# A change to a kernel

A Trainium2 kernel in raw Bass. Each change is traced through the code before it is run; then its result is given, and at the end why.

## The inputs

The reference program's inputs, by name, type and shape:

~~~text
x: float32 [16, 1024, 128]
adj: int32 [16, 1024, 1024]
L0_gnn_kernel_1: float32 [128, 256]
L0_gnn_bias_1: float32 [256]
L0_gnn_gamma_1: float32 [256]
L0_gnn_beta_1: float32 [256]
L0_gnn_kernel_2: float32 [256, 128]
L0_gnn_bias_2: float32 [128]
L0_gnn_gamma_2: float32 [128]
L0_gnn_beta_2: float32 [128]
L1_gnn_W: float32 [128, 128]
L1_gnn_a: float32 [256]
L2_gnn_a_0: float32 [128, 1]
L2_gnn_a_1: float32 [128, 1]
L2_gnn_a_2: float32 [128, 1]
L2_gnn_a_3: float32 [128, 1]
L3_gnn_W: float32 [128, 128]
L3_gnn_a: float32 [256, 1]
~~~

## The kernel

This version passes the check below. Parts that the changes do not touch are left out, as marked.

~~~python
import numpy as np
import concourse.bass as bass
from concourse import mybir
from contextlib import ExitStack
def gnn_stack_kernel(nc, x_in, adj, k1, b1, g1, be1, k2, b2, g2, be2,
                     w_l1, a_l1, a2_0, a2_1, a2_2, a2_3, w_l3, a_l3, out):
    fp32, i32 = mybir.dt.float32, mybir.dt.int32
    fp16, bf16, u8 = mybir.dt.float16, mybir.dt.bfloat16, mybir.dt.uint8
    ALU = mybir.AluOpType
    ACT = mybir.ActivationFunctionType
    AXX = mybir.AxisListType.X
    P = 128
    B, N, D = x_in.shape
    T = N // P
# ... lines 15 to 18 left out
    NT = B * T
    LN_EPS, BN_EPS, SLOPE = 1e-5, 1e-3, 0.2
# ... lines 21 to 28 left out
    with ctx:
# ... lines 30 to 41 left out
        ident = sb("ident", [P, P])
        ones = sb("ones", [P, P])
        k1_sb = sb("k1_sb", [P, C0])
        k2_sb = sb("k2_sb", [P, O2, P])
        b1_sb, g1_sb, be1_sb = sb("b1_sb", [P, O2]), sb("g1_sb", [P, O2]), sb("be1_sb", [P, O2])
        b2_sb, g2_sb, be2_sb = sb("b2_sb", [P, 1]), sb("g2_sb", [P, 1]), sb("be2_sb", [P, 1])
        mhalf = sb("mhalf", [P, T])
        ident_bf = sb("ident_bf", [P, P], bf16)
        k1T = sb("k1T", [P, O2, P])
        deg_all, sq_all = sb("deg_all", [P, NT]), sb("sq_all", [P, NT])
        rdeg_all = sb("rdeg_all", [P, NT])
        g_acc = sb("g_acc", [P, P + 1])
        k12, c_rep = sb("k12", [P, P]), sb("c_rep", [P, P])
        mean1, rstd_1, scale1, shift1 = (sb(n, [P, O2]) for n in ("mean1", "rstd_1", "scale1", "shift1"))
        stats_2 = sb("stats_2", [P, B * CH, 6])
        r_top = sb("r_top", [P, B])
        rec_top = sb("rec_top", [P, 3, T])
        spread = sb("spread", [P, O2])
        bound_B = sb("bound_B", [P, 1])
        norm_W = sb("norm_W", [P, 1])
        ps = ctx.enter_context(nc.psum_tensor("ps", [P, 8, HALF], fp32))
        weights_in = sem("weights_in")
        ident_zero, ident_ready = sem("ident_zero"), sem("ident_ready")
        wT_made, wT_kept, reps_made = sem("wT_made"), sem("wT_kept"), sem("reps_made")
        v_made, k1T_made = sem("v_made"), sem("k1T_made")
        store_ctx = ctx.enter_context(ExitStack())
        def pair(k):
            return ps[:, 2 * k:2 * k + 2, :].rearrange("p a b -> p (a b)")
        loads0 = [(k1_sb[:, :], k1), (k2_sb[:, :, :], k2.rearrange("(o p) d -> p o d", p=P)),
                  (b1_sb[:, :], b1.rearrange("(o p) -> p o", p=P)), (g1_sb[:, :], g1.rearrange("(o p) -> p o", p=P)),
                  (be1_sb[:, :], be1.rearrange("(o p) -> p o", p=P)),
                  (b2_sb[:, :], b2.rearrange("(p o) -> p o", o=1)), (g2_sb[:, :], g2.rearrange("(p o) -> p o", o=1)),
                  (be2_sb[:, :], be2.rearrange("(p o) -> p o", o=1))]
        with nc.allow_non_contiguous_dma("small weight vectors"), nc.Block() as block:
            @block.sync
            def _(sp):
                for dst, src in loads0:
                    sp.dma_start(dst, src).then_inc(weights_in, 16)
            @block.gpsimd
            def _(pool):
                pool.memset(ident[:, :], 0.0).then_inc(ident_zero, 1)
                pool.memset(mhalf[:, :], -0.5)
                pool.wait_ge(ident_zero, 1)
                pool.affine_select(out=ident[:, :], in_=ident[:, :], compare_op=ALU.not_equal, fill=1.0,
                                   base=0, pattern=[[-1, P]], channel_multiplier=1).then_inc(ident_ready, 1)
            @block.tensor
            def _(pe):
                pe.wait_ge(weights_in, 16 * len(loads0))
                pe.wait_ge(ident_ready, 1)
                for o in range(O2):
                    last = nc.tensor.transpose(ps[:, o, 0:P], k1_sb[:, o * P:o * P + P], ident[:, :])
                last.then_inc(k1T_made, 1)
            @block.vector
            def _(dve):
                dve.memset(ones[:, :], 1.0)
                dve.wait_ge(ident_ready, 1)
                nc.vector.tensor_copy(ident_bf[:, :], ident[:, :])
                dve.wait_ge(k1T_made, 1)
                for o in range(O2):
                    nc.vector.tensor_copy(k1T[:, o, :], ps[:, o, 0:P])
        whT_dram = nc.dram_tensor("whT_scratch", (B, P, N), fp32).ap()
        maskT_dram = nc.dram_tensor("maskT_scratch", (B, P, T, N), bf16).ap()
        pTf_dram = nc.dram_tensor("pTf_scratch", (B, P, N), fp32).ap()
        NT = B * T
        RSCALE = 1024.0
        ROW_MAX = 6e4
        X0W = 2 * P + 1
        GW = P + 1
        maskT = sb("maskT", [P, B, T, N], u8, store_ctx)
        NA = 4
        with ExitStack() as a_ctx:
            def sba(name, shape, dt=fp32):
                return sb(name, shape, dt, a_ctx)
            adj_r = sba("adj_r", [P, NA, N], i32)
            adj_b = sba("adj_b", [P, 2, T, N], bf16)
            xa = sba("xa", [P, T, P])
            x0 = sba("x0", [P, 2, T, X0W], fp16)
# ... lines 119 to 134 stand in the diff
                def _(sp):
                    def graph(b, first):
                        if not first:
                            sp.wait_ge(a_h, b)
                        sp.dma_start(xa[:, :, :], x_v[b]).then_inc(a_x_in, 16)
                        for r in range(T):
                            if not (first and r < NA):
                                sp.wait_ge(a_adj_used, b * T + r - NA + 1)
                            sp.dma_start(adj_r[:, r % NA, :], adj[b, r * P:r * P + P, :]).then_inc(a_adj_in[r % NA], 16)
                    graph(0, True)
                    with sp.Fori(1, B) as b:
                        graph(b, False)
                @block.gpsimd
                def _(pool):
                    with pool.Fori(0, B) as b:
                        pool.wait_ge(a_var, b + 1)
                        pool.tensor_tensor(rs_a[:, :], rs_a[:, :], mhalf[:, :], ALU.pow).then_inc(a_rstd, 1)
                @block.vector
                def _(dve):
                    def head(b, par, c):
                        if c == 0:
                            dve.wait_ge(a_x_in, b * 16 + 16)
                            for t in range(T):
                                nc.vector.bn_stats(st_a[:, t, :], xa[:, t, :])
                            dve.drain()
                            for t in range(T):
# ... lines 161 to 207 stand in the diff
                        head(0, 0, c)
                    graph(0, 0, True, False)
                    with dve.Fori(0, B // 2 - 1) as k:
                        graph(k * 2 + 1, 1, False, False)
# ... lines 212 to 246 stand in the diff
                                pe.wait_ge(a_kept, n - 1)
                            for r in range(T):
# ... lines 249 to 272 stand in the diff
            eg, cov, m_row = sbm("eg", [P, GW]), sbm("cov", [P, P]), sbm("m_row", [1, P])
            z, sk2, shr = sbm("z", [P, C0]), sbm("sk2", [P, O2, P]), sbm("shr", [P, O2, P])
            var_1, inv_var = sbm("var_1", [P, O2]), sbm("inv_var", [P, O2])
            (m_eg, m_row_made, m_row_kept, m_mm, m_cov, m_u, m_z, m_var_made, m_var, m_rstd, m_scaled, m_k12) = (stage_sem(n) for n in (
                "m_eg", "m_row_made", "m_row_kept", "m_mm", "m_cov", "m_u", "m_z", "m_var_made", "m_var", "m_rstd", "m_scaled", "m_k12"))
            with nc.Block() as block:
                @block.gpsimd
                def _(pool):
                    pool.wait_ge(m_var, 1)
                    pool.tensor_tensor(rstd_1[:, :], var_1[:, :], mhalf[:, 0:O2], ALU.pow).then_inc(m_rstd, 1)
                @block.tensor
                def _(pe):
                    pe.wait_ge(m_eg, 1)
                    nc.tensor.transpose(ps[0:1, 0, 0:P], eg[:, P:GW], ident[:, :]).then_inc(m_row_made, 1)
                    pe.wait_ge(m_row_kept, 1)
                    nc.tensor.matmul(ps[:, 1, 0:P], m_row[0:1, :], m_row[0:1, :], start=True, stop=True).then_inc(m_mm, 1)
                    pe.wait_ge(m_cov, 1)
                    nc.tensor.matmul(ps[:, 2, 0:C0], cov[:, :], k1_sb[:, :], start=True, stop=True).then_inc(m_u, 1)
                    pe.wait_ge(m_z, 1)
                    for o in range(O2):
                        nc.tensor.matmul(ps[:, 3, o:o + 1], z[:, o * P:o * P + P], ones[:, 0:1], start=True, stop=True)
                        last = nc.tensor.matmul(ps[:, 3, O2 + o:O2 + o + 1], k1_sb[:, o * P:o * P + P], eg[:, P:GW],
                                                start=True, stop=True)
                    last.then_inc(m_var_made, 1)
                    pe.wait_ge(m_scaled, 1)
                    for o in range(O2):
                        nc.tensor.matmul(ps[:, 4, 0:P], k1T[:, o, :], sk2[:, o, :], start=(o == 0), stop=(o == O2 - 1))
                    for o in range(O2):
                        last = nc.tensor.matmul(ps[:, 5, 0:P], shr[:, o, :], k2_sb[:, o, :], start=(o == 0), stop=(o == O2 - 1))
                    last.then_inc(m_k12, 1)
                @block.vector
                def _(dve):
                    nc.vector.tensor_scalar(eg[:, :], g_acc[:, :], 1.0 / (B * N), None, ALU.mult).then_inc(m_eg, 1)
                    dve.wait_ge(m_row_made, 1)
                    nc.vector.tensor_copy(m_row[:, :], ps[0:1, 0, 0:P]).then_inc(m_row_kept, 1)
                    dve.wait_ge(m_mm, 1)
                    nc.vector.tensor_tensor(cov[:, :], eg[:, 0:P], ps[:, 1, 0:P], ALU.subtract).then_inc(m_cov, 1)
                    dve.wait_ge(m_u, 1)
                    nc.vector.tensor_tensor(z[:, :], k1_sb[:, :], ps[:, 2, 0:C0], ALU.mult).then_inc(m_z, 1)
                    dve.wait_ge(m_var_made, 1)
                    nc.vector.tensor_scalar(var_1[:, :], ps[:, 3, 0:O2], 0.0, BN_EPS, ALU.max, ALU.add).then_inc(m_var, 1)
                    nc.vector.tensor_copy(spread[:, :], ps[:, 3, O2:2 * O2])
                    dve.drain()
                    nc.vector.tensor_tensor(spread[:, :], spread[:, :], spread[:, :], ALU.mult)
                    nc.vector.reciprocal(inv_var[:, :], var_1[:, :])
                    dve.drain()
                    nc.vector.tensor_tensor(spread[:, :], spread[:, :], inv_var[:, :], ALU.mult)
                    nc.vector.tensor_tensor(mean1[:, :], b1_sb[:, :], ps[:, 3, O2:2 * O2], ALU.add)
                    dve.drain()
                    nc.vector.tensor_tensor(shift1[:, :], b1_sb[:, :], mean1[:, :], ALU.subtract)
                    dve.wait_ge(m_rstd, 1)
                    nc.vector.tensor_tensor(scale1[:, :], rstd_1[:, :], g1_sb[:, :], ALU.mult)
                    dve.drain()
                    nc.vector.tensor_tensor(shift1[:, :], shift1[:, :], scale1[:, :], ALU.mult)
                    dve.drain()
                    nc.vector.tensor_tensor(shift1[:, :], shift1[:, :], be1_sb[:, :], ALU.add)
                    dve.drain()
                    for o in range(O2):
                        nc.vector.tensor_scalar(sk2[:, o, :], k2_sb[:, o, :], scale1[:, o:o + 1], None, ALU.mult)
                        last = nc.vector.tensor_scalar(shr[:, o, :], ones[:, :], shift1[:, o:o + 1], None, ALU.mult)
                    last.then_inc(m_scaled, 1)
                    dve.wait_ge(m_k12, 1)
                    nc.vector.tensor_copy(k12[:, :], ps[:, 4, 0:P])
                    nc.vector.tensor_copy(c_rep[:, :], ps[:, 5, 0:P])
        with ExitStack() as b_ctx:
            def sbb(name, shape, dt=fp32):
                return sb(name, shape, dt, b_ctx)
            whT_b = sbb("whT_b", [P, 2, N])
            mask_b = sbb("mask_b", [P, 2, T, N], bf16)
            row = sbb("row", [P, T, P])
            rdg_b = sbb("rdg_b", [P, T])
            row_hi, row_lo = sbb("row_hi", [P, 2, T, P], fp16), sbb("row_lo", [P, 2, T, P], fp16)
            pT_b = sbb("pT_b", [P, 2, N])
            b_whT_in = [stage_sem(f"b_whT_in{k}") for k in range(2)]
            b_mask_out = [stage_sem(f"b_mask_out{k}") for k in range(2)]
            b_pT_out = [stage_sem(f"b_pT_out{k}") for k in range(2)]
# ... lines 349 to 354 left out
            with nc.Block() as block:
                @block.sync
                def _(sp):
                    def load(b, par, fresh):
                        if not fresh:
                            sp.wait_ge(b_row_made, b - 1)
                        sp.dma_start(whT_b[:, par, :], whT_dram[bass.ds(b, 1)].rearrange("a p n -> (a p) n")).then_inc(b_whT_in[par], 16)
                    def save(b, par):
                        sp.wait_ge(b_mask, (b + 1) * MC)
                        sp.dma_start(maskT_dram[bass.ds(b, 1)].rearrange("a p t n -> (a p) t n"), mask_b[:, par, :, :]).then_inc(b_mask_out[par], 16)
                        sp.wait_ge(b_pT, b + 1)
                        sp.dma_start(pTf_dram[bass.ds(b, 1)].rearrange("a p n -> (a p) n"), pT_b[:, par, :]).then_inc(b_pT_out[par], 16)
                    load(0, 0, True)
                    load(1, 1, True)
                    with sp.Fori(0, B // 2 - 1) as k:
# ... lines 370 to 378 left out
                def _(dve):
                    def graph(b, par, fresh):
                        dve.drain()
                        nc.vector.tensor_copy(rdg_b[:, :], rdeg_all[:, bass.ds(b * T, T)])
                        dve.wait_ge(b_row_made, b + 1)
                        nc.vector.tensor_tensor(row[:, :, :], psR.rearrange("p (t d) -> p t d", t=T),
                                                c_rep[:, :].unsqueeze(1).to_broadcast([P, T, P]), ALU.add)
                        dve.drain()
                        nc.vector.tensor_scalar(rdg_b[:, :], rdg_b[:, :], RSCALE, None, ALU.mult)
                        dve.drain()
                        nc.vector.tensor_tensor(row[:, :, :], row[:, :, :],
                                                rdg_b[:, :].unsqueeze(2).to_broadcast([P, T, P]), ALU.mult)
                        dve.drain()
                        nc.vector.tensor_reduce(r_top[:, bass.ds(b, 1)], row[:, :, :].rearrange("p t d -> p (t d)"), AXX, ALU.max,
                                                apply_absolute_value=True)
                        dve.drain()
                        nc.vector.tensor_scalar(row[:, :, :], row[:, :, :], ROW_MAX, -ROW_MAX, ALU.min, ALU.max).then_inc(b_row, 1)
                        dve.wait_ge(b_hi, b + 1)
                        nc.vector.tensor_tensor(row_lo[:, par, :, :], row[:, :, :], row_hi[:, par, :, :], ALU.subtract).then_inc(b_lo, 1)
                    def stats(b, par):
                        dve.wait_ge(b_pT, b + 1)
                        for c in range(CH):
                            last = nc.vector.bn_stats(stats_2[:, bass.ds(b * CH + c, 1), :].rearrange("p a s -> p (a s)"),
                                                      pT_b[:, par, c * HALF:(c + 1) * HALF])
                        last.then_inc(b_stats, 1)
                    graph(0, 0, True)
                    graph(1, 1, True)
                    with dve.Fori(0, B // 2 - 1) as k:
                        for par in range(2):
                            stats(k * 2 + par, par)
                            graph(k * 2 + 2 + par, par, False)
# ... lines 410 to 412 left out
                def _(act):
                    def widen(b, par, m):
                        nc.scalar.copy(mask_b[:, par, m * TC:(m + 1) * TC, :],
                                       maskT[:, bass.ds(b, 1), m * TC:(m + 1) * TC, :].rearrange("p a t n -> p (a t) n")).then_inc(b_mask, 1)
                    def graph(b, par, k, fresh):
                        if not fresh:
                            act.wait_ge(b_mask_out[par], k * 16)
                            act.wait_ge(b_p_made, b - 1)
                        for m in range(MC // 2):
                            widen(b, par, m)
                        act.wait_ge(b_row, b + 1)
                        nc.scalar.copy(row_hi[:, par, :, :], row[:, :, :]).then_inc(b_hi, 1)
                        for m in range(MC // 2, MC):
                            widen(b, par, m)
                    def people(b, par, k, fresh):
# ... lines 428 to 431 left out
                        nc.scalar.activation(pT_b[:, par, :], psP[par], ACT.Identity, bias=b2_sb[:, 0:1],
                                             scale=1.0 / RSCALE).then_inc(b_pT, 1)
                    graph(0, 0, 0, True)
                    graph(1, 1, 0, True)
                    people(0, 0, 0, True)
                    graph(2, 0, 1, False)
                    people(1, 1, 0, True)
                    graph(3, 1, 1, False)
                    with act.Fori(1, B // 2 - 1) as k:
                        for par in range(2):
                            people(k * 2 + par, par, k, False)
                            graph(k * 2 + 2 + par, par, k + 1, False)
# ... lines 444 to 446 left out
                def _(pe):
# ... lines 448 to 473 left out
                    with pe.Fori(1, B // 2 - 1) as k:
# ... lines 475 to 491 left out
        with nc.allow_non_contiguous_dma("small weight vectors"), nc.Block() as block:
# ... lines 493 to 497 left out
            def _(pe):
                pe.wait_ge(weights_in, 16 * (len(loads0) + len(loads1)))
                nc.tensor.transpose(ps[:, 0, 0:P], w1_sb[:, :], ident[:, :])
                nc.tensor.transpose(ps[:, 1, 0:P], w3_sb[:, :], ident[:, :]).then_inc(wT_made, 1)
# ... lines 502 to 521 left out
        STEEP = 2.0 ** 64
# ... lines 523 to 526 left out
        with ExitStack() as c_ctx:
# ... lines 528 to 582 left out
                S["B", n] = csem(f"B_{n}")
            S["B", "ring"] = [csem(f"B_ring{k}") for k in range(4)]
# ... lines 585 to 591 left out
            with nc.Block() as block:
# ... lines 593 to 597 left out
                def _(pe):
                    nc.tensor.transpose(ps[0:1, 0, 0:P], a2_sb[:, 0:1], ident[:, :]).then_inc(c_arow_made, 1)
# ... lines 600 to 604 left out
                def _(dve):
# ... lines 606 to 617 left out
                    nc.vector.tensor_scalar(pen_id[:, :], ident[:, :], PEN, None, ALU.mult)
# ... lines 619 to 645 left out
                    nc.vector.tensor_tensor(sh_2[:, :], be2_sb[:, :], sh_2[:, :], ALU.subtract)
            with nc.Block() as block:
                @block.sync
                def _(sp):
                    def load_mask(x, ring_x, slots, used, b, j):
                        if not (isinstance(b, int) and b == 0 and j < slots):
                            sp.wait_ge(used, b * T + j - slots + 1)
                        sp.dma_start(ring_x[:, j % slots, :], maskT_dram[bass.ds(b, 1), :, j, :].rearrange("a p n -> (a p) n")) \
                            .then_inc(S[x, "ring"][j % slots], 16)
                    def load_q(b):
                        if not (isinstance(b, int) and b == 0):
                            sp.wait_ge(S["A", "qT_made"], b)
                        sp.dma_start(qT[:, :], pTf_dram[bass.ds(b, 1)].rearrange("a p n -> (a p) n")).then_inc(S["A", "q_in"], 16)
                    def run(i, hasC, hasB, hasA, next_q):
                        if hasA:
                            if not isinstance(i, int) or i > 0:
                                sp.wait_ge(S["A", "done"], i)
                            sp.dma_start(xA[:, :, :], x_v[bass.ds(i, 1)].rearrange("a p t d -> (a p) t d")).then_inc(S["A", "x_in"], 16)
# ... lines 664 to 675 left out
                        if hasC:
                            sp.wait_ge(S["C", "done"], i - 1)
                            sp.dma_start(out_v[bass.ds(i - 2, 1)].rearrange("a p t d -> (a p) t d"), xC[:, :, :]).then_inc(S["C", "out"], 16)
# ... lines 679 to 692 left out
                    with sp.Fori(2, B - 1) as i:
# ... lines 694 to 699 left out
                def _(pool):
# ... lines 701 to 712 left out
                    with pool.Fori(2, B) as i:
# ... lines 714 to 716 left out
                def _(dve):
# ... lines 718 to 734 left out
                    def normed(x, b, src, dst, relu):
                        dve.wait_ge(S[x, "rstd"], b + 1)
                        for t in range(T):
                            last = nc.vector.tensor_scalar(dst[:, t, 0:P], src[:, t, :], mv_c[x][:, t, 0:1], rs_c[x][:, t:t + 1],
                                                           ALU.subtract, ALU.mult)
                        if relu:
                            dve.drain()
                            last = nc.vector.tensor_scalar(dst[:, :, 0:P], dst[:, :, 0:P], 0.0, None, ALU.max)
                        last.then_inc(S[x, "h"], 1)
# ... lines 744 to 746 left out
                    def exponents(x, b, slot):
# ... lines 748 to 751 left out
                        nc.vector.tensor_scalar(te[:, :], cols[:, :, 0], top[:, 0:1], None, ALU.subtract)
# ... lines 753 to 767 left out
                    def low(x, b, k):
                        dve.wait_ge(S[x, "hi"], 2 * b + k + 1)
                        nc.vector.tensor_tensor(fac[x][:, k, :, PW:XW], prod[:, k, :, :], fac[x][:, k, :, 0:PW],
                                                ALU.subtract).then_inc(S[x, "fac"], 1)
# ... lines 772 to 776 left out
                    def make_neg(x, b, j):
                        dve.wait_ge(S[x, "pos"], b * T + j + 1)
                        nc.vector.tensor_tensor(masks[x][:, 1, j, :], ring[x][:, j % MR, :], masks[x][:, 0, j, :],
                                                ALU.subtract).then_inc(S[x, "mask"], 1)
# ... lines 781 to 784 left out
                    def quotients():
# ... lines 786 to 790 left out
                        nc.vector.reciprocal(rec[:, :], rec[:, :])
                        dve.drain()
                    def off_tile(b, j):
                        dve.wait_ge(S["B", "ring"][j % 4], (b * (T // 4) + j // 4 + 1) * 16)
                        nc.vector.tensor_scalar(off[:, j % 4, :], off[:, j % 4, :], 1.0, 0.0, ALU.subtract, ALU.min).then_inc(S["B", "off"], 1)
# ... lines 796 to 799 left out
                    def run(i, hasC, hasB, hasA):
# ... lines 801 to 815 left out
                        if hasB:
                            normed("B", i - 1, xB, hV, True)
# ... lines 818 to 826 left out
                        if hasA:
                            normed("A", i, xA, hN, False)
                        if hasC:
                            gather("C", i - 2, 4, 0)
                        if hasB:
                            dve.wait_ge(S["B", "hi"], i)
                            nc.vector.tensor_tensor(g_lo[:, :], hTB[:, :], g_hi[:, :], ALU.subtract)
                            dve.wait_ge(S["B", "ahi"], i)
                            nc.vector.tensor_tensor(ag_lo[:, :], ahB[:, :], ag_hi[:, :], ALU.subtract).then_inc(S["B", "lo"], 1)
# ... lines 836 to 894 left out
                        for c in range(T):
# ... lines 896 to 899 left out
                            if hasB:
                                dve.wait_ge(S["B", "tile"], (i - 1) * T + c + 1)
                                nc.vector.tensor_scalar(recB[:, c:c + 1], Q_SLOTS[c % 2][:, 0, P:PW], TINY, None, ALU.max)
                                dve.drain()
                                nc.vector.reciprocal(recB[:, c:c + 1], recB[:, c:c + 1])
# ... lines 905 to 918 left out
                        if hasB:
                            normed("C", i - 1, xC, hN, False)
# ... lines 921 to 948 left out
                    with dve.Fori(2, B) as i:
# ... lines 950 to 953 left out
                def _(act):
                    def up(x, b, c, q, before):
# ... lines 956 to 958 left out
                        elif before:
                            act.wait_ge(S[before[0], "agg"], (before[1] + 1) * T + c - 1)
                        nc.scalar.mul(up_part[:, c % 2, :], Q_SLOTS[q][:, 0, 0:XW], ex[x][:, 2, c:c + 1]).then_inc(S[x, "up"], 1)
                    def relu_hT(x, b, slot):
                        act.wait_ge(S[x, "hT_made"], b + 1)
                        nc.scalar.activation(hT[:, :], P_SLOTS[slot], ACT.Relu).then_inc(S[x, "hT"], 1)
# ... lines 965 to 969 left out
                    def indicate(x, b, j):
# ... lines 971 to 975 left out
                                act.wait_ge(S["B", "tile"], (b + 1) * T)
                        nc.scalar.activation(masks[x][:, 0, j, :], s_row[x][:, :], ACT.Relu, bias=steep_t[x][:, j:j + 1],
                                             scale=STEEP).then_inc(S[x, "ind"], 1)
# ... lines 979 to 984 left out
                    def score_exps(b, j):
# ... lines 986 to 988 left out
                        nc.scalar.activation(lk[:, j % 2, :], P_SLOTS[j % 2], ACT.Exp, scale=1.0 - SLOPE)
                        nc.scalar.activation(wts[:, j, :], P_SLOTS[j % 2], ACT.Exp, bias=shiftB[:, 0:1],
                                             scale=SLOPE).then_inc(S["B", "exps"], 1)
                    def run(i, hasC, hasB, hasA):
                        for c in range(T):
                            if hasC:
                                up("C", i - 2, c, c % 2, ("A", i - 1) if hasB and hasA or not isinstance(i, int) or i == B else ("C", i - 3))
                            if c == 3 and hasB:
# ... lines 997 to 1000 left out
                                nc.scalar.mul(ahB[:, :], hTB[:, :], a2_use[:, 0:1]).then_inc(S["B", "ah"], 1)
# ... lines 1002 to 1060 left out
                    with act.Fori(2, B) as i:
# ... lines 1062 to 1065 left out
                def _(pe):
# ... lines 1067 to 1082 left out
                    def turn_h(x, b, src, slot, used):
                        take(free_p, slot, S[x, used], b + 1)
                        pe.wait_ge(S[x, "h"], b + 1)
                        for t in range(T):
                            last = nc.tensor.transpose(P_SLOTS[slot][:, t * P:t * P + P], src[:, t, 0:P], ident[:, :])
# ... lines 1088 to 1138 left out
                        last.then_inc(S["B", "tile"], 1)
                    def run(i, hasC, hasB, hasA):
                        for c in range(T):
                            if hasC:
                                attend("C", i - 2, c, c % 2)
                            if c == 1 and hasA:
                                take(free_p, 1, S["A", "x1"], i + 1)
                                pe.wait_ge(S["A", "q"], i + 1)
                                for t in range(T):
                                    last = nc.tensor.transpose(P_SLOTS[1][:, t * P:t * P + P], qT[:, t * P:t * P + P], ident[:, :])
# ... lines 1149 to 1184 left out
                    with pe.Fori(2, B) as i:
# ... lines 1186 to 1198 left out
        with nc.Block() as block:
            @block.vector
            def _(dve):
                nc.vector.tensor_tensor(apart[:, :], sq_all[:, :], deg_all[:, :], ALU.subtract)
# ... lines 1203 to 1255 left out
        def any_norm_dve(dve, count):
# ... lines 1257 to 1264 left out
            for t in range(T):
                nc.vector.tensor_scalar(cen[:, t, :], xg[:, t, :], lmv[:, t, 0:1], lrs[:, t:t + 1], ALU.subtract, ALU.mult)
            dve.drain()
            nc.vector.tensor_scalar(hg[:, :, :], cen[:, :, :], 0.0, None, ALU.max).then_inc(h_ready, 1)
        with nc.allow_non_contiguous_dma("column blocks of adj"), nc.Block() as block:
            @block.sync
            def _(sp):
                with sp.If(sp.value_load(redo[0:1, 0:1]) != 0):
                    with sp.Fori(0, B) as b:
                        sp.wait_ge(y_saved, b * T * 16 + 16)
                        sp.dma_start(xg[:, :, :], x_v[b]).then_inc(x_loaded, 16)
                        with sp.Fori(0, T) as t:
                            n = b * T + t
                            sp.wait_ge(y_saved, n * 16 + 16)
                            sp.dma_start(adj_i[:, :].rearrange("p (t c) -> p t c", t=T),
                                         adj_cols[b, :, :, bass.ts(t, P)]).then_inc(adj_loaded, 16)
                            sp.wait_ge(w_ready, n + 1)
                            sp.dma_start(w_dram[b, bass.ts(t, P), :], pro[:, :]).then_inc(w_saved, 16)
# ... lines 1283 to 1288 left out
            def _(pool):
                with pool.If(pool.value_load(redo[0:1, 0:1]) != 0):
                    pool.memset(nmax[:, :], 0.0).then_inc(y_saved, 16)
                    with pool.Fori(0, B) as b:
# ... lines 1293 to 1296 left out
            def _(dve):
                with dve.If(dve.value_load(redo[0:1, 0:1]) != 0):
                    with dve.Fori(0, B) as b:
                        dve.wait_ge(x_loaded, b * 16 + 16)
                        any_norm_dve(dve, b + 1)
                        with dve.Fori(0, T) as t:
# ... lines 1303 to 1310 left out
                            nc.vector.tensor_scalar(sco[:, :], msk[:, :], 1.0, NEG_SOFT, ALU.subtract, ALU.mult)
# ... lines 1312 to 1316 left out
                            nc.vector.reciprocal(rinv[:, :], rsum[:, :])
# ... lines 1318 to 1324 left out
                            for o in range(O2):
                                last = nc.vector.bn_stats(stats1[:, o, bass.ds(n, 1), :].rearrange("p a s -> p (a s)"),
# ... lines 1327 to 1330 left out
            def _(act):
                with act.If(act.value_load(redo[0:1, 0:1]) != 0):
                    with act.Fori(0, B) as b:
                        with act.Fori(0, T) as t:
                            n = b * T + t
                            act.wait_ge(logits_ready, n + 1)
                            nc.scalar.activation(pro[:, :], sco[:, :], ACT.Exp, bias=nmax[:, 0:1],
                                                 accum_out=rsum[:, 0:1]).then_inc(exp_ready, 1)
# ... lines 1339 to 1344 left out
            def _(pe):
                with pe.If(pe.value_load(redo[0:1, 0:1]) != 0):
                    with pe.Fori(0, B) as b:
                        with pe.Fori(0, T) as t:
                            n = b * T + t
                            pe.wait_ge(adj_real, n + 1)
                            for r in range(T):
                                last = nc.tensor.transpose(pair(0)[:, r * P:r * P + P], tmp[:, r * P:r * P + P], ident[:, :])
                            last.then_inc(adjT_made, 1)
                            pe.wait_ge(w_ready, n + 1)
                            for r in range(T):
                                last = nc.tensor.transpose(pair(1)[:, r * P:r * P + P], pro[:, r * P:r * P + P], ident[:, :])
# ... lines 1357 to 1369 left out
        with nc.Block() as block:
            @block.sync
            def _(sp):
                with sp.If(sp.value_load(redo[0:1, 0:1]) != 0):
                    with sp.Fori(0, B) as b:
                        sp.wait_ge(pT_saved, b * 16 + 16)
                        sp.dma_start(w_all[:, :, :], w_dram[b].rearrange("(t p) r -> p t r", p=P)).then_inc(w_in, 16)
                        with sp.Fori(0, T) as t:
# ... lines 1378 to 1392 left out
            def _(dve):
                with dve.If(dve.value_load(redo[0:1, 0:1]) != 0):
# ... lines 1395 to 1400 left out
                    with dve.Fori(0, B) as b:
                        with dve.Fori(0, T) as t:
# ... lines 1403 to 1405 left out
                            for o in range(O2):
                                nc.vector.tensor_scalar(yn[:, o, :], yT[:, o, :], mv1[:, o, 0:1], sc1[:, o:o + 1],
                                                        ALU.subtract, ALU.mult)
# ... lines 1409 to 1416 left out
                        for c in range(CH):
                            last = nc.vector.bn_stats(stats2[:, bass.ds(b * CH + c, 1), :].rearrange("p a s -> p (a s)"),
# ... lines 1419 to 1423 left out
            def _(act):
                with act.If(act.value_load(redo[0:1, 0:1]) != 0):
                    with act.Fori(0, B) as b:
                        with act.Fori(0, T) as t:
                            n = b * T + t
                            act.wait_ge(rk_made, n + 2)
                            nc.scalar.copy(RK[:, bass.ds(t, 1), :].rearrange("p a d -> p (a d)"), ps[:, 0, 0:P]).then_inc(rk_ready, 1)
                act.end_ifs()
            @block.tensor
            def _(pe):
                with pe.If(pe.value_load(redo[0:1, 0:1]) != 0):
                    with pe.Fori(0, B) as b:
                        with pe.Fori(0, T) as t:
# ... lines 1437 to 1456 left out
        with nc.Block() as block:
            @block.sync
            def _(sp):
                with sp.If(sp.value_load(redo[0:1, 0:1]) != 0):
                    with sp.Fori(0, B) as b:
# ... lines 1462 to 1464 left out
                        for layer in range(LAYERS):
                            with sp.Fori(0, T) as t:
                                n = (b * LAYERS + layer) * T + t
                                sp.wait_ge(tile_done, n + 1)
                                sp.dma_start(adj_i[:, :], adj[b, bass.ts(t, P), :]).then_inc(row_loaded, 16)
# ... lines 1470 to 1474 left out
            def _(pool):
                with pool.If(pool.value_load(redo[0:1, 0:1]) != 0):
# ... lines 1477 to 1480 left out
                    with pool.Fori(0, B * LAYERS) as m:
# ... lines 1482 to 1484 left out
            def norm_dve(dve, count):
# ... lines 1486 to 1493 left out
                for t in range(T):
                    nc.vector.tensor_scalar(cen[:, t, :], xg[:, t, :], lmv[:, t, 0:1], lrs[:, t:t + 1],
                                            ALU.subtract, ALU.mult)
# ... lines 1497 to 1499 left out
            def _(dve):
                with dve.If(dve.value_load(redo[0:1, 0:1]) != 0):
# ... lines 1502 to 1506 left out
                    with dve.Fori(0, B) as b:
                        dve.drain()
                        dve.wait_ge(g_loaded, b * 32 + 32)
                        nc.vector.tensor_scalar(pT[:, :], pT[:, :], mv2[:, 0, 0:1], sc2[:, 0:1], ALU.subtract, ALU.mult)
# ... lines 1511 to 1514 left out
                        for layer in range(LAYERS):
# ... lines 1516 to 1520 left out
                            with dve.Fori(0, T) as t:
# ... lines 1522 to 1524 left out
                                if layer == 1:
                                    dve.memset(sco[:, :], 0.0)
                                    nc.vector.memset(msk[:, :], 0.0)
                                    nc.vector.tensor_copy(si[:, :], Sc[:, bass.ds(t, 1)]).then_inc(row_real, 1)
# ... lines 1529 to 1539 left out
                                else:
                                    nc.vector.tensor_copy(si[:, :], Sc[:, bass.ds(t, 1)])
# ... lines 1542 to 1550 left out
                                nc.vector.tensor_scalar(tmp[:, :], msk[:, :], 1.0, NEG_BIG, ALU.subtract, ALU.mult)
# ... lines 1552 to 1556 left out
                                nc.vector.reciprocal(rinv[:, :], rsum[:, :])
# ... lines 1558 to 1564 left out
                                xt = xg[:, bass.ds(t, 1), :].rearrange("p a d -> p (a d)")
# ... lines 1566 to 1578 left out
            def _(act):
                with act.If(act.value_load(redo[0:1, 0:1]) != 0):
                    with act.Fori(0, B) as b:
                        for layer in range(LAYERS):
# ... lines 1583 to 1593 left out
                            with act.Fori(0, T) as t:
                                n = m * T + t
                                if layer == 1:
                                    act.wait_ge(row_real, b * T + t + 1)
                                    for k in range(4):
                                        last = nc.scalar.mul(ah[:, k, :], hT[:, bass.ts(t, P)], a2_sb[:, k:k + 1])
# ... lines 1600 to 1606 left out
                                nc.scalar.activation(pro[:, :], sco[:, :], ACT.Exp, bias=nmax[:, 0:1],
                                                     accum_out=rsum[:, 0:1]).then_inc(ex_ready, 1)
# ... lines 1609 to 1615 left out
            def _(pe):
                with pe.If(pe.value_load(redo[0:1, 0:1]) != 0):
                    with pe.Fori(0, B) as b:
                        pe.wait_ge(q_ready, b + 1)
                        for t in range(T):
                            last = nc.tensor.transpose(pair(0)[:, t * P:t * P + P], pT[:, t * P:t * P + P], ident[:, :])
                        last.then_inc(qT_made, 1)
                        for layer in range(LAYERS):
                            m = b * LAYERS + layer
                            pe.wait_ge(hn_ready, m + 1)
                            for t in range(T):
                                last = nc.tensor.transpose(pair(0)[:, t * P:t * P + P], hg[:, t, :], ident[:, :])
# ... lines 1628 to 1639 left out
                            with pe.Fori(0, T) as t:
# ... lines 1641 to 1649 left out
                                for r in range(T):
                                    last = nc.tensor.transpose(pair(0)[:, r * P:r * P + P], pro[:, r * P:r * P + P], ident[:, :])
# ... lines 1652 to 1675 left out
~~~

## The check

Each version is built for the chip and then run in the instruction-level simulator with its race detector on. The run must end, and the outputs must be finite and agree with the reference within bounds. A version can fail by a data race, a semaphore race, a deadlock, NaN or inf, wrong values, a read of memory that it has not written, or a refusal by the build. The simulator fills memory that was never written with NaN and refuses most reads of bytes that still belong to an earlier tile. The race detector takes semaphore waits and drains, with what follows from them, as order. Queue order serves between TensorE's matmuls and transposes, except in the row-tile case below; on another engine it does not order a compute instruction's write after an earlier compute instruction's read, whatever the distance. It also counts as data races, when nothing orders them, two engines on one PSUM bank and 32-partition quadrant, reads included; two matmuls from different row tiles of one tiling mode into one bank and quadrant; and two Pool instructions in which different Q7 cores both read or both write the same 16 partitions, the cores being counted from each operand's start partition. A wait on an engine's compute instruction covers its earlier compute instructions. Most reads of SBUF or PSUM bytes last written under another tensor's name are refused, padding included.

## Change 1, to the kernel above

~~~diff
--- before.py
+++ after.py
@@ -119,16 +119,18 @@
             whn = sba("whn", [P, T, GW])
             whT_s = sba("whT_s", [P, N])
             st_a, mv_a, rs_a = sba("st_a", [P, T, 6]), sba("mv_a", [P, T, 2]), sba("rs_a", [P, T])
-            tmp_a = sba("tmp_a", [P, 2, P])
+            sf_a = sba("sf_a", [P, T])
             dga, dgm, rdg = sba("dga", [P, T]), sba("dgm", [P, T]), sba("rdg", [P, T])
             a_adj_in = [stage_sem(f"a_adj_in{k}") for k in range(NA)]
-            (a_x_in, a_adj_used, a_var, a_rstd, a_h, a_turned, a_kept, a_wh_made, a_deg, a_tmp,
+            (a_x_in, a_adj_used, a_var, a_rstd, a_h, a_turned, a_kept, a_wh_made, a_deg, a_shift, a_norm,
              a_wh, a_sums_made, a_gram_kept, a_whT_kept, a_whT_out) = (stage_sem(n) for n in (
-                "a_x_in", "a_adj_used", "a_var", "a_rstd", "a_h", "a_turned", "a_kept", "a_wh_made", "a_deg", "a_tmp",
+                "a_x_in", "a_adj_used", "a_var", "a_rstd", "a_h", "a_turned", "a_kept", "a_wh_made", "a_deg", "a_shift", "a_norm",
                 "a_wh", "a_sums_made", "a_gram_kept", "a_whT_kept", "a_whT_out"))
             psT = [ps[:, k, :].bitcast(bf16) for k in range(2)]
-            psW = [ps[:, 2 + k, :] for k in range(2)]
-            psG = ps[:, 4, 0:GW]
+            NW = 4
+            LAG = 3
+            psW = [ps[:, 2 + k // 2, (k % 2) * 256:(k % 2) * 256 + 256] for k in range(NW)]
+            psG = [ps[:, 4 + k, 0:GW] for k in range(2)]
             psWT = ps[:, 6:8, :].rearrange("p a b -> p (a b)")
             with nc.Block() as block:
                 @block.sync
@@ -161,47 +163,40 @@
                                 nc.vector.bn_aggr(mv_a[:, t, :], st_a[:, t, :])
                             dve.drain()
                             nc.vector.tensor_scalar(rs_a[:, :], mv_a[:, :, 1], LN_EPS, None, ALU.add).then_inc(a_var, 1)
-                        if c == 3:
+                        if c == 2:
                             dve.wait_ge(a_rstd, b + 1)
-                            for t in range(T):
-                                nc.vector.tensor_scalar(xa[:, t, :], xa[:, t, :], mv_a[:, t, 0:1], rs_a[:, t:t + 1],
-                                                        ALU.subtract, ALU.mult)
-                        if c == 4:
-                            nc.vector.tensor_scalar(xa[:, :, :], xa[:, :, :], 0.0, None, ALU.max)
-                        if c == 5:
+                            nc.vector.scalar_tensor_tensor(sf_a[:, :], mv_a[:, :, 0], -1.0, rs_a[:, :], ALU.mult,
+                                                           ALU.mult).then_inc(a_shift, 1)
+                        if c == 6:
+                            dve.wait_ge(a_norm, b + 1)
                             nc.vector.tensor_copy(x0[:, par, :, 0:P], xa[:, :, :])
                         dve.wait_ge(a_adj_in[c % NA], (b * (T // NA) + c // NA + 1) * 16)
                         nc.vector.tensor_copy(adj_b[:, par, c, :], adj_r[:, c % NA, :]).then_inc(a_adj_used, 1)
                         dve.drain()
-                        if c == T - 1:
-                            nc.vector.tensor_tensor(x0[:, par, :, P:2 * P], xa[:, :, :], x0[:, par, :, 0:P],
+                        if c == 6:
+                            nc.vector.tensor_tensor(x0[:, par, :, GW:X0W], xa[:, :, :], x0[:, par, :, 0:P],
                                                     ALU.subtract).then_inc(a_h, 1)
-                    def tail(b, c, first):
-                        n = b * T + c
-                        q = psW[c % 2]
-                        dve.wait_ge(a_wh_made, n + 1)
-                        nc.vector.tensor_scalar(dgm[:, c:c + 1], q[:, 2 * P:2 * P + 1], 1.0, None, ALU.max)
-                        nc.vector.tensor_copy(dga[:, c:c + 1], q[:, 2 * P:2 * P + 1])
-                        dve.drain()
-                        nc.vector.reciprocal(rdg[:, c:c + 1], dgm[:, c:c + 1]).then_inc(a_deg, 1)
-                        if c == 0 and not first:
+                    def tail(b, par, c, first):
+                        q = psW[c % NW]
+                        dve.wait_ge(a_wh_made, b * T + c + 1)
+                        nc.vector.tensor_scalar(dgm[:, c:c + 1], q[:, P:GW], 1.0, None, ALU.max)
+                        dve.drain()
+                        nc.vector.reciprocal(rdg[:, c:c + 1], dgm[:, c:c + 1])
+                        nc.vector.tensor_copy(dga[:, c:c + 1], q[:, P:GW]).then_inc(a_deg, 1)
+                        if c == 3 and not first:
                             dve.wait_ge(a_sums_made, b)
-                        dve.wait_ge(a_tmp, n + 1)
-                        nc.vector.scalar_tensor_tensor(whn[:, c, 0:P], q[:, P:2 * P], rdg[:, c:c + 1], tmp_a[:, c % 2, :],
-                                                       ALU.mult, ALU.add).then_inc(a_wh, 1)
-                        if c == 1 and not first:
-                            nc.vector.tensor_tensor(g_acc[:, :], g_acc[:, :], psG, ALU.add).then_inc(a_gram_kept, 1)
+                            nc.vector.tensor_tensor(g_acc[:, :], g_acc[:, :], psG[1 - par], ALU.add).then_inc(a_gram_kept, 1)
                     def graph(b, par, first, last):
                         for c in range(T):
-                            tail(b, c, first)
+                            tail(b, par, c, first)
                             if not last:
                                 head(b + 1, 1 - par, c)
                         dve.drain()
                         nc.vector.tensor_copy(rdeg_all[:, bass.ds(b * T, T)], rdg[:, :])
                         nc.vector.tensor_copy(deg_all[:, bass.ds(b * T, T)], dga[:, :])
                         dve.drain()
-                    nc.vector.memset(g_acc[:, :], 0.0)
                     nc.vector.memset(whn[:, :, :], 1.0)
+                    nc.vector.memset(g_acc[:, :], 0.0).then_inc(a_gram_kept, 1)
                     nc.vector.memset(x0[:, :, :, :], 1.0)
                     dve.drain()
                     for c in range(T):
@@ -212,35 +207,60 @@
                         graph(k * 2 + 2, 0, False, False)
                     graph(B - 1, 1, False, True)
                     dve.wait_ge(a_sums_made, B)
-                    nc.vector.tensor_tensor(g_acc[:, :], g_acc[:, :], psG, ALU.add).then_inc(a_gram_kept, 1)
+                    nc.vector.tensor_tensor(g_acc[:, :], g_acc[:, :], psG[1], ALU.add).then_inc(a_gram_kept, 1)
                 @block.scalar
                 def _(act):
-                    def graph(b, first):
-                        for c in range(T):
-                            n = b * T + c
-                            act.wait_ge(a_turned, n + 1)
-                            nc.scalar.activation(maskT[:, bass.ds(b, 1), c, :].rearrange("p a r -> p (a r)"), psT[c % 2], ACT.Square,
-                                                 accum_out=sq_all[:, bass.ds(n, 1)]).then_inc(a_kept, 1)
-                            act.wait_ge(a_deg, n + 1)
-                            nc.scalar.mul(tmp_a[:, c % 2, :], psW[c % 2][:, 0:P], rdg[:, c:c + 1]).then_inc(a_tmp, 1)
+                    def normed(b, t0, t1):
+                        if t0 == 0:
+                            act.wait_ge(a_shift, b + 1)
+                        for t in range(t0, t1):
+                            last = nc.scalar.activation(xa[:, t, :], xa[:, t, :], ACT.Relu, bias=sf_a[:, t:t + 1], scale=rs_a[:, t:t + 1])
+                        if t1 == T:
+                            last.then_inc(a_norm, 1)
+                    def divide(b, c):
+                        act.wait_ge(a_deg, b * T + c + 1)
+                        nc.scalar.mul(whn[:, c, 0:P], psW[c % NW][:, 0:P], rdg[:, c:c + 1]).then_inc(a_wh, 1)
+                    def keep_whT(b, first):
                         act.wait_ge(a_sums_made, b + 1)
                         if not first:
                             act.wait_ge(a_whT_out, b * 16)
                         nc.scalar.copy(whT_s[:, :], psWT).then_inc(a_whT_kept, 1)
                         act.wait_ge(a_whT_kept, b + 1)
                         act.dma_start(whT_dram[bass.ds(b, 1)].rearrange("a p n -> (a p) n"), whT_s[:, :]).then_inc(a_whT_out, 16)
-                    graph(0, True)
-                    with act.Fori(1, B) as b:
-                        graph(b, False)
+                    def graph(b, first, second, last):
+                        for c in range(T):
+                            n = b * T + c
+                            act.wait_ge(a_turned, n + 1)
+                            nc.scalar.activation(maskT[:, bass.ds(b, 1), c, :].rearrange("p a r -> p (a r)"), psT[c % 2], ACT.Square,
+                                                 accum_out=sq_all[:, bass.ds(n, 1)]).then_inc(a_kept, 1)
+                            if c > 0:
+                                divide(b, c - 1)
+                            elif not first:
+                                divide(b - 1, T - 1)
+                            if c == LAG and not first:
+                                keep_whT(b - 1, second)
+                            if 3 < c < 6 and not last:
+                                normed(b + 1, (c - 4) * (T // 2), (c - 3) * (T // 2))
+                    normed(0, 0, T)
+                    graph(0, True, False, False)
+                    graph(1, False, True, False)
+                    with act.Fori(2, B - 1) as b:
+                        graph(b, False, False, False)
+                    graph(B - 1, False, False, True)
+                    divide(B - 1, T - 1)
+                    keep_whT(B - 1, False)
                     act.wait_ge(a_whT_out, B * 16)
                 @block.tensor
                 def _(pe):
-                    def sums(b, c):
+                    def sums(b, par, c):
                         pe.wait_ge(a_wh, b * T + c + 1)
-                        nc.tensor.matmul(psG, whn[:, c, 0:P], whn[:, c, :], start=(c == 0), stop=(c == T - 1))
-                        return nc.tensor.transpose(psWT[:, c * P:c * P + P], whn[:, c, 0:P], ident[:, :])
+                        nc.tensor.matmul(psG[par], whn[:, c, 0:P], whn[:, c, :], start=(c == 0), stop=(c == T - 1))
+                        last = nc.tensor.transpose(psWT[:, c * P:c * P + P], whn[:, c, 0:P], ident[:, :])
+                        if c == T - 1:
+                            last.then_inc(a_sums_made, 1)
                     def graph(b, par, first):
                         pe.wait_ge(a_h, b + 1)
+                        pe.wait_ge(a_adj_used, (b + 1) * T)
                         for c in range(T):
                             n = b * T + c
                             if not (first and c < 2):
@@ -249,24 +269,34 @@
                                 last = nc.tensor.transpose(psT[c % 2][:, r * P:r * P + P], adj_b[:, par, r, c * P:c * P + P],
                                                            ident_bf[:, :])
                             last.then_inc(a_turned, 1)
-                            if not (first and c < 2):
-                                pe.wait_ge(a_wh, n - 1)
+                            if not (first and c < NW):
+                                pe.wait_ge(a_wh, n - NW + 1)
+                            q = psW[c % NW]
                             for r in range(T):
-                                last = nc.tensor.matmul(psW[c % 2][:, 0:X0W], adj_b[:, par, r, c * P:c * P + P], x0[:, par, r, :],
-                                                        start=(r == 0), stop=(r == T - 1))
+                                adj_rc = adj_b[:, par, r, c * P:c * P + P]
+                                h1, h2 = x0[:, par, r, 0:GW], x0[:, par, r, GW:X0W]
+                                if r < T - 1:
+                                    nc.tensor.matmul(q[:, 0:GW], adj_rc, h1, start=(r == 0), stop=False)
+                                    nc.tensor.matmul(q[:, 0:P], adj_rc, h2, start=False, stop=False)
+                                else:
+                                    nc.tensor.matmul(q[:, 0:P], adj_rc, h2, start=False, stop=False)
+                                    last = nc.tensor.matmul(q[:, 0:GW], adj_rc, h1, start=False, stop=True)
                             last.then_inc(a_wh_made, 1)
-                            if c == 2 and not first:
-                                pe.wait_ge(a_gram_kept, b)
-                                pe.wait_ge(a_whT_kept, b)
-                            if c >= 2:
-                                sums(b, c - 2)
-                        sums(b, T - 2)
-                        sums(b, T - 1).then_inc(a_sums_made, 1)
+                            if c == LAG:
+                                pe.wait_ge(a_gram_kept, b if not first else 1)
+                                if not first:
+                                    pe.wait_ge(a_whT_kept, b)
+                            if c >= LAG:
+                                sums(b, par, c - LAG)
+                            elif not first:
+                                sums(b - 1, 1 - par, c - LAG + T)
                     graph(0, 0, True)
                     with pe.Fori(0, B // 2 - 1) as k:
                         graph(k * 2 + 1, 1, False)
                         graph(k * 2 + 2, 0, False)
                     graph(B - 1, 1, False)
+                    for c in range(T - LAG, T):
+                        sums(B - 1, 1, c)
         with ExitStack() as m_ctx:
             def sbm(name, shape, dt=fp32):
                 return sb(name, shape, dt, m_ctx)
~~~

### Trace

1. The hunks, in order.
 - Declarations: `tmp_a` becomes `sf_a`; `a_tmp` goes; `a_shift` and `a_norm` arrive; `psW` becomes four 256-column slots in banks 2 and 3; `psG` becomes two, in banks 4 and 5.
 - Vector `head`: normalisation moves to ScalarE; `sf_a` is made at c == 2; `x0` high and low parts are made at c == 6, with `a_h` there.
 - Vector `tail` and `graph`: the degree comes from column P; the `whn` write leaves; the `psG[1 - par]` add moves to c == 3; a memset now increments `a_gram_kept`.
 - Scalar: `normed`; `divide` and `keep_whT`, one tile or graph late.
 - Tensor: split matmuls h1 and h2, `a_wh` wait at distance NW, `sums` late by LAG = 3 and carried into the next graph.

2. Shapes. `psWT` spans two banks, 1024 columns, and `psWT[:, c*P:c*P+P]` with T tiles fits T = 8, which also agrees with `c == 6` being below T - 1. X0W = 257 and GW = 129, so h1 is columns 0:129 (high part and the ones column) and h2 is 129:257, 128 columns. A slot of 256 fp32 is 1024 bytes, so slots 0 and 1 fill bank 2 and slots 2 and 3 fill bank 3.

3. Does the split accumulation give the right sums? For r = 0, h1 starts with `start=(r == 0)`, writing q[0:129] and setting bits; h2 with `start=False` adds on q[0:128]. The last r runs h2 and then h1. Columns 0:128 receive high plus low, column 128 the degree. A start in slot 1 clears the bits of bank 2, slot 0 included, but group c = 0 has issued its last matmul by then, and the Trainium skill's PSUM page says only bits are cleared, not data. The values stand.

4. Does the ones column survive? `x0` is memset to 1.0 whole; `head` rewrites 0:P and GW:X0W only. Column P stays 1.0, written under the name `x0`. Closed.

5. Does the normalisation chain order its buffers? Pool makes `rs_a` and increments `a_rstd`; VectorE waits, makes `sf_a`, increments `a_shift`; ScalarE waits b + 1 and applies Relu in place on `xa`, incrementing `a_norm`; VectorE waits `a_norm` at c == 6. The next write of `rs_a` and `sf_a` comes in a later head, after that wait. The next `xa` load waits `a_h`, incremented by the last reader. -mean·rstd as bias with rstd as scale is the same affine. Closed.

6. Can the pipeline deadlock? Trip b = 0: `normed(0, 0, T)` needs `a_shift` 1, from the prologue head at c = 2. PE then waits `a_h` 1 and `a_adj_used` 8, both from the prologue. At n = 4 PE waits `a_wh` >= 1, which is divide(0), issued after Square(1), needing `a_turned` 2; already given. At c = 3 of the first graph, `a_gram_kept` >= 1 comes from the memset. Middle trip b = 1: c = 0, 1, 2 run sums(0, 5..7), the last giving `a_sums_made` 1; at c = 3 PE needs `a_gram_kept` 1 and `a_whT_kept` 1. ScalarE reaches `keep_whT(0)` after Square and divide(2), all fed by groups that PE has already issued. Last trip: `divide(B-1, 7)` follows the loop, `sums` 5..7 follow on PE, and `keep_whT(B-1)` waits B. No cycle is found.

7. `psG` reuse. PE at graph b, c = 3 starts `psG[par]`; its last reader is the add in graph b - 1's tail 3, which makes the count b (one from the memset, b - 1 adds). The wait is for b. The add in graph b reads the other bank. Closed by `pe.wait_ge(a_gram_kept, b if not first else 1)`.

8. `whn` reuse: divide(b, 5) writes column block 5 after Square(b, 6), which needs `a_turned` of tile 6 in graph b; PE ran sums(b-1, 5) in c = 0 of that graph, earlier in its queue. Ordered.

9. Do two engines meet in one `psW` bank? Tile 0 is slot 0, bank 2; tile 1 is slot 1, bank 2 as well. After `last.then_inc(a_wh_made, 1)` for tile 0, VectorE `tail` c = 0 passes `dve.wait_ge(a_wh_made, 1)` and reads `q[:, P:GW]` in bank 2, all 128 partitions. PE meanwhile goes to c = 1. In the first graph it has no `a_kept` wait (c < 2), does eight transposes into bank 1, and has no `a_wh` wait, as `first and c < NW`. It then writes `q[:, 0:GW]` of slot 1 in bank 2. Nothing PE waited on follows tail 0.

10. Could a steady-state wait close it? Take n = 9 (b = 1, c = 1), slot 1. PE waits `a_kept` >= 8, covering the Square of tiles 0..7, and `a_wh` >= 6, covering divide of tiles 0..5. At the preceding trip, sums(0, 5) also wants `a_wh` 6; sums(0, 6) comes after the matmuls of n = 9. Tail of tile 8 and divide of tile 8, readers of bank 2 slot 0, are covered by none of these. The wait at distance 4 protects the same slot, not the other half of the bank.

11. The same holds for readers against each other: `divide(b, 0)` on ScalarE reads bank 2 after `a_deg` of tile 0, while VectorE goes on to tail 1, reading bank 2 slot 1 after `a_wh_made` of tile 1. Tail 1 waits on no divide. The PSUM page says disjoint columns of one bank and quadrant still collide, reads with reads included, and the check counts that as a data race. Before the change each `psW` slot had a bank of its own.

12. Weighing. Numerics, semaphore counts and buffer reuse close; legality shows no fault in the operands printed. The unordered PE write in bank 2 or 3 against the VectorE read of the neighbouring slot exists from tile 1 of the first graph and recurs on each pair, with the ScalarE and VectorE reads as a second case. The forecast is a data race of the PSUM bank kind.

Verdict before the run: it fails with a data race (chance of passing: 4 in 100).

### Result

The version failed with a data race.

~~~text
PsumBankConflict: PSUM bank conflict (core 0): DVE READ(ps) and the earlier PE WRITE(ps) both use PSUM bank 2, partitions 0-31, and nothing orders them: the earlier instruction is PE instruction #46 and engine DVE is only synchronized with PE instructions through #26.
Prior Instruction I-1004 :  PE Matmult out=[dt.float32@ps_set+1280:[[4096, 128], [1, 128]]] in=[dt.float16@x0_set+1414:[[4112, 128], [1, 128]], dt.bfloat16@adj_b_set+5248:[[16384, 128], [1, 128]]] start_tensor_calc=False stop_tensor_calc=False tile_size=(128, 128) tile_position=(0, 0) 
Current Instruction I-259 : DVE TensorScalarPtr wait:S[a_wh_made]>=1 out=[dt.float32@dgm_set:[[8, 128], [1, 1]]] in=[dt.float32@ps_set+1152:[[4096, 128], [1, 1]], 1] op0=AluOpType.max reverse0=False op1=AluOpType.bypass reverse1=False apply_transpose=False is_tensor_scalar_addr=False is_scalar_tensor_tensor=False is_tensor_tensor_scan=False negate_second_output=False 
~~~

## Trying a fix

Step 9 found it: PE #46 writes `ps_set+1280`, slot 1 of bank 2, while DVE's first tail reads element 1152, slot 0's degree column, ordered only through PE #26. The fix tried here gives each slot its own bank. Banks 0, 1 and 4 to 7 are taken, so two slots remain.

~~~diff
--- before.py
+++ after.py
@@ -128,7 +128,7 @@
                 "a_wh", "a_sums_made", "a_gram_kept", "a_whT_kept", "a_whT_out"))
             psT = [ps[:, k, :].bitcast(bf16) for k in range(2)]
-            NW = 4
+            NW = 2
             LAG = 3
-            psW = [ps[:, 2 + k // 2, (k % 2) * 256:(k % 2) * 256 + 256] for k in range(NW)]
+            psW = [ps[:, 2 + k, :] for k in range(NW)]
             psG = [ps[:, 4 + k, 0:GW] for k in range(2)]
             psWT = ps[:, 6:8, :].rearrange("p a b -> p (a b)")
~~~

Each `psW` slot now owns a bank, and `a_wh >= n - 1` makes PE wait for the divide of tile n - 2, which itself follows that tile's degree reads. The next tail follows through `a_wh_made`. The new risk is a deadlock from the shorter distance, but divide n - 2 follows Square n - 1, whose transposes PE has already issued. `psG` and `psWT` handoffs keep their counts. A hidden fault elsewhere remains the main doubt. Chance of passing: 88 in 100.

The patched version passed the check.

The run confirms the cure: with a bank per `psW` slot, the check finds no race or deadlock and accepts the values. It does not cover a chip, where the patched version was not run. No wait line was added, but `NW = 2` makes the `a_wh` wait stricter, and in the first graph it now stands before tiles 2 and 3 too; the patch mends the ScalarE and VectorE pair of step 11 too. It gives up the four-slot ring: the `a_wh` wait before the matmuls of tile n is again for n - 1, as in the kernel before the change, where a VectorE instruction gave that count. A bank for each slot is one cure, not the only one that the rule allows: slots may share a bank where every two accesses to it by different engines are ordered. The two edits were tested only together.

## Why change 1 failed

The deciding rule is the check's: two engines on one PSUM bank and 32-partition quadrant need an order, whichever columns they touch. The Trainium skill's PSUM page has the same rule for the chip, disjoint columns included, and reports error 1004 and wrong reads. A chip would therefore be harmed whenever the two accesses overlap in time (not run). Before the change, each of the two `psW` slots had a bank of its own, so the wait for the slot also guarded the bank.

The trace in hindsight. Steps 9 and 10 decided it, and both hold: the first finds the unordered pair in the first graph, the second shows that no steady-state wait closes it.

The second case, step 11 (`divide(b, 0)` on ScalarE against tail 1 on VectorE), stands by the code but was not reported. The patched version lacks it: tile 1 has bank 3, and tile 2 returns to bank 2 only after `a_wh` covers tile 0.

The patched version keeps the split sums, the `sums` lag and the `a_gram_kept` counts, so its pass agrees with steps 6 and 7 in the simulator, though with the shorter ring for step 6. It agrees with step 3 on the split sums too; it does not test that step's point about a start in slot 1 clearing the bits of slot 0, since no two slots share a bank there.

To carry over. When a change puts several PSUM slots into one bank, check that every two accesses by different engines to that bank and quadrant are ordered, whichever slots they touch and reads against reads included. A reuse wait that covers only the last user of the same slot does not give that order.
